# A change to a kernel

A Trainium2 kernel in raw Bass. Each change is traced through the code before it is run; then its result is given, and at the end why.

## The inputs

From the reference program:

~~~python
kernel_name = 'mk_decoder_postln_d1_seqx_r8_e80d7c'
~~~

The reference program's inputs, by name, type and shape:

~~~text
x: float32 [8, 256, 128]
ctx_1024: float32 [8, 256, 128]
L0_attn_ln_scale: float32 [128]
L0_attn_ln_bias: float32 [128]
L0_attn_qkv_kernel: float32 [128, 3, 1024]
L0_attn_out_kernel: float32 [1024, 128]
L0_xattn_Wq: float32 [128, 128]
L0_xattn_Wk: float32 [128, 128]
L0_xattn_Wv: float32 [128, 128]
L0_xattn_gru_wih: float32 [384, 128]
L0_xattn_gru_whh: float32 [384, 128]
L0_xattn_gru_bih: float32 [384]
L0_xattn_gru_bhh: float32 [384]
L0_xattn_slot_norm_w: float32 [128]
L0_xattn_input_norm_w: float32 [128]
L0_ffn_w_g: float32 [128, 8]
L0_ffn_c_fc: float32 [8, 128, 512]
L0_ffn_c_proj: float32 [8, 512, 128]
~~~

## The kernel

This version passes the check below. Parts that the changes do not touch are left out, as marked.

~~~python
from contextlib import ExitStack
import concourse.bass as bass
from concourse import mybir
F32 = mybir.dt.float32
BF16 = mybir.dt.bfloat16
I32 = mybir.dt.int32
U32 = mybir.dt.uint32
ALU = mybir.AluOpType
ACT = mybir.ActivationFunctionType
AX = mybir.AxisListType
P = 128
B8 = 8
S, B, D = 8, 256, 128
N = S * B
T = N // P
H, DH = 16, 64
HP = H // 2
SG = 4
GL = T // SG
QB = 32
ITERS = 3
E, TOPK, F = 8, 2, 512
CAP = int(TOPK * 1.25 * N / E)
CAP += CAP % 2
CT = CAP // P
NT = E * CT
FC = F // P
NOWHERE = 1 << 20
OFF = -1.0e30
NEG_INF = -1.0e9
LN_EPS, RMS_EPS, SUM_EPS, OUT_EPS = 1e-6, 1e-6, 1e-6, 1e-5
def build(nc, x, ctx_in, ln_scale, ln_bias, qkv_w, out_w, Wq, Wk, Wv, wih, whh, bih, bhh,
          slot_w, input_w, w_g, c_fc, c_proj, out):
    with ExitStack() as ctx:
        def sb(name, shape, dt=F32):
            return ctx.enter_context(nc.sbuf_tensor(name, shape, dt))
        def sem(name):
            return ctx.enter_context(nc.semaphore(name))
        ps = ctx.enter_context(nc.psum_tensor("ps", [P, 8, 512], F32))
        xg = sb("xg", [P, T, D])
        ctx_t = sb("ctx_t", [P, T, D])
        wqkv = sb("wqkv", [P, 3 * H * DH])
        wo = sb("wo", [P, HP, D])
        x1T = sb("x1T", [P, N])
        x1n = sb("x1n", [P, T, D])
# ... lines 46 to 48 left out
        ident = sb("ident", [P, P])
# ... lines 50 to 52 left out
        before = sb("before", [P, P], BF16)
        zeros = sb("zeros", [P, 8 * D])
        lnv = sb("lnv", [P, 8])
        st = sb("st", [P, T, 6])
        mv = sb("mv", [P, T, 2])
        var = sb("var", [P, T])
        rs = sb("rs", [P, T])
        rt = sb("rt", [P, T])
        xn = sb("xn", [P, GL, D])
        lnT = sb("lnT", [P, GL * P])
        pool_a = sb("pool_a", [P, HP * 512])
        pool_k = sb("pool_k", [P, HP * GL * 2 * P])
# ... lines 65 to 76 left out
        w_nat = sb("w_nat", [P, 9, D])
        w_kq = sb("w_kq", [P, D])
        w_v = sb("w_v", [P, D])
        w_ih = sb("w_ih", [P, 3 * D])
        w_hh = sb("w_hh", [P, 3 * D])
        b_rows = sb("b_rows", [3, 2, 3 * D])
        b_sum = sb("b_sum", [3, 4 * D])
        b_part = sb("b_part", [3, 4 * D])
        b_cut = sb("b_cut", [3, 4 * D], BF16)
        bias = sb("bias", [P, 4 * D], BF16)
        wg = sb("wg", [P, E])
        cfc = sb("cfc", [P, 2, F])
        cpr = sb("cpr", [P, 2, FC, D])
        c_st = sb("c_st", [P, T, 6])
        c_mv = sb("c_mv", [P, T, 2])
        c_r = sb("c_r", [P, T])
        sq = sb("sq", [P, T])
        r_h = sb("r_h", [P, T])
        cT = pool_a[:, 0:N]
        snh = pool_a[:, N:N + 4 * 512].rearrange("p (r n) -> p r n", r=4)
        at = [0]
        def carve(pool, n):
            at[0] += n
            assert at[0] <= pool.shape[1], at[0]
            return pool[:, at[0] - n:at[0]]
# ... lines 102 to 107 left out
        sn = carve(pool_k, 512).rearrange("p (r t d) -> p r t d", r=2, t=2)
        tmp = carve(pool_k, 256).rearrange("p (t d) -> p t d", t=2)
        tmp2 = carve(pool_k, 256).rearrange("p (t d) -> p t d", t=2)
        sq_out = carve(pool_k, 256)
        n_mx = sb("n_mx", [P, 2, 2])
        den = sb("den", [P, 2, 2])
        r_sum = sb("r_sum", [P, 2])
# ... lines 115 to 123 left out
        part = [xg, ctx_t]
# ... lines 125 to 158 left out
        x2_rows = nc.dram_tensor("x2_rows", [N, D], F32, kind="Internal").ap()
        results = nc.dram_tensor("results", [TOPK * N, D], F32, kind="Internal").ap()
        ld_x, ld_x_rest, ld_ctx, ld_w, ld_wo, ld_vec = (sem(n) for n in ("ld_x", "ld_x_rest", "ld_ctx", "ld_w", "ld_wo", "ld_vec"))
        consts = sem("consts")
        zeroed = sem("zeroed")
        dve_link = sem("dve_link")
        xn_ready = sem("xn_ready")
        b0_full, b0_free = sem("b0_full"), sem("b0_free")
        b1_full, b1_free_dve, b1_free_act = sem("b1_full"), sem("b1_free_dve"), sem("b1_free_act")
        o_full, o_free = sem("o_full"), sem("o_free")
        s_full0, s_full1, s_free0, s_free1 = sem("s_full0"), sem("s_full1"), sem("s_free0"), sem("s_free1")
        shifted, exped, probs, spread = sem("shifted"), sem("exped"), sem("probs"), sem("spread")
        pv0, pv1, ctx0, ctx1 = sem("pv0"), sem("pv1"), sem("ctx0"), sem("ctx1")
        ld_small, ld_bias, ld_in = sem("ld_small"), sem("ld_bias"), sem("ld_in")
        turned_w, w_done_dve, w_done_act = sem("turned_w"), sem("w_done_dve"), sem("w_done_act")
        c_scaled, c_rs = sem("c_scaled"), sem("c_rs")
        cT_full, cT_free, kq_full, kq_free, v_full, v_free = (sem(n) for n in ("cT_full", "cT_free", "kq_full", "kq_free", "v_full", "v_free"))
        x1_ready, x1T_full, x1T_free, h0_full, h0_free, x1n_ready = (sem(n) for n in (
            "x1_ready", "x1T_full", "x1T_free", "h0_full", "h0_free", "x1n_ready"))
# ... lines 178 to 198 left out
        def b0_item(sg, k):
            return B0_ITEMS * sg + k
        def b1_item(sg, k):
            return B1_ITEMS * sg + k
        def wait(eng, s, value):
            if not (isinstance(value, int) and value <= 0):
                eng.wait_ge(s, value)
        BLOCKS = ITERS * B8
        @block.sync
        def _(sp):
            def load_tokens(g0, g1, loaded):
# ... lines 210 to 255 left out
        def _(pool):
# ... lines 257 to 278 left out
            pool.iota(iota_i[:, :], pattern=[[1, E]], base=0, channel_multiplier=0).then_inc(consts, 1)
            pool.iota(row_i[:, :], pattern=[[P, TOPK * T]], base=1, channel_multiplier=1).then_inc(consts, 1)
            pool.iota(iota_pi[:, :], pattern=[[1, P]], base=0, channel_multiplier=0).then_inc(consts, 1)
            pool.wait_ge(c_rs, 1)
            for g in range(4):
                rows4 = ctx_t[:, 4 * g:4 * g + 4, :]
                pool.tensor_tensor(rows4, rows4, c_r[:, 4 * g:4 * g + 4].unsqueeze(2).to_broadcast([P, 4, D]), ALU.mult
                                   ).then_inc(c_scaled, 1)
            pool.wait_ge(h0_free, 4)
            pool.tensor_copy(x1n[:, :, :], h[:, :, :]).then_inc(x1n_ready, 1)
            pool.wait_ge(h_ready, BLOCKS)
            pool.memset(hot_hi[:, :, 2 * NT:P], 0.0).then_inc(padded, 1)
            pool.wait_ge(hi_ready, 1)
# ... lines 292 to 319 left out
        def _(pe):
            def turn_tokens(sg):
                pe.wait_ge(xn_ready, sg + 1)
                wait(pe, b0_free, b0_item(sg, 0))
                for g in range(GL):
                    last = pe.transpose(ps[:, 0, g * P:(g + 1) * P], xn[:, g, :], ident[:, :])
                last.then_inc(b0_full, 1)
# ... lines 327 to 345 left out
            def scores(sg, first, g):
                n = GL * sg + g
                if g == 0:
                    pe.wait_ge(b0_free, b0_item(sg, 1 + HP))
                    pe.wait_ge(b1_free_dve, b1_item(sg, HP))
                    pe.wait_ge(b1_free_act, HP * sg + HP)
                for half in range(2):
                    if not (first and g == 0):
                        pe.wait_ge(s_free1 if half else s_free0, n)
                    for k in range(4):
                        hp = 4 * half + k
                        last = pe.matmul(ps[:, 2 + 2 * half + k // 2, (k % 2) * 256:(k % 2) * 256 + 256],
                                         qT[:, hp, g * P:(g + 1) * P],
                                         kz[:, hp, g, :, :].rearrange("p z n -> p (z n)"), start=True, stop=True)
                    last.then_inc(s_full1 if half else s_full0, 1)
            def weigh(sg, g, first):
                n = GL * sg + g
                pe.wait_ge(spread, n + 1)
                pe.wait_ge(b0_free, b0_item(sg, 2 + HP + g))
                pe.wait_ge(b1_free_dve, b1_item(sg, HP + 1 + g))
                for half in range(2):
                    if not (first and g == 0):
                        pe.wait_ge(ctx1 if half else ctx0, n)
                        if half == 1:
                            pe.wait_ge(o_free, n)
                    for hd in range(8 * half, 8 * half + 8):
                        lo = (hd % 2) * DH
                        last = pe.matmul(ps[lo:lo + DH, 6 + half, (hd // 2 % 4) * P:(hd // 2 % 4 + 1) * P],
                                         v[:, g, hd * DH:(hd + 1) * DH], pbd[:, g % 2, hd, :],
                                         start=True, stop=True)
                    last.then_inc(pv1 if half else pv0, 1)
            def output(n):
                pe.wait_ge(ld_wo, 16)
                pe.wait_ge(ctx0, n + 1)
                pe.wait_ge(ctx1, n + 1)
                for hp in range(HP):
                    last = pe.matmul(ps[:, 7, 0:P], ctxT[:, hp, :], wo[:, hp, :], start=(hp == 0), stop=(hp == HP - 1))
                last.then_inc(o_full, 1)
            def supergroup(sg, first, final):
                project(sg)
                if not first:
                    weigh(sg - 1, 2, False)
                scores(sg, first, 0)
                if not first:
                    output(GL * sg - 2)
                    weigh(sg - 1, 3, False)
                scores(sg, first, 1)
                if not first:
                    output(GL * sg - 1)
                values(sg)
                weigh(sg, 0, first)
                scores(sg, first, 2)
                if not final:
                    turn_tokens(sg + 1)
                output(GL * sg)
                weigh(sg, 1, first)
                scores(sg, first, 3)
                output(GL * sg + 1)
            pe.wait_ge(consts, 5)
            turn_tokens(0)
            pe.wait_ge(ld_w, 16)
            pe.wait_ge(zeroed, 4)
            supergroup(0, True, False)
            with pe.Fori(1, SG - 1) as sg:
                supergroup(sg, False, False)
            supergroup(SG - 1, False, True)
            weigh(SG - 1, 2, False)
            output(T - 2)
            weigh(SG - 1, 3, False)
            output(T - 1)
            pe.wait_ge(ld_small, 16 * 5)
            pe.wait_ge(s_free0, T)
            pe.wait_ge(s_free1, T)
            pe.matmul(ps[:, 2, 0:P], w_nat[:, 1, :], w_nat[:, 0, :], start=True, stop=True)
            for k in range(2, 5):
                pe.transpose(ps[:, 2, (k - 1) * P:k * P], w_nat[:, k, :], ident[:, :])
            for k in range(5, 9):
                last = pe.transpose(ps[:, 3, (k - 5) * P:(k - 4) * P], w_nat[:, k, :], ident[:, :])
            last.then_inc(turned_w, 1)
            pe.wait_ge(w_done_dve, 4)
            for q in range(4):
                pe.wait_ge(c_scaled, q + 1)
                for k in range(4):
                    last = pe.transpose(ps[:, 2 + q, k * P:(k + 1) * P], ctx_t[:, 4 * q + k, :], ident[:, :])
                last.then_inc(cT_full, 1)
            for q in range(4):
                pe.wait_ge(cT_free, q + 1)
                pe.matmul(ps[:, 2 + q, :], w_kq[:, :], cT[:, 512 * q:512 * q + 512], start=True, stop=True
                          ).then_inc(kq_full, 1)
            for q in range(4):
                pe.wait_ge(kq_free, q + 1)
                for k in range(4):
                    last = pe.matmul(ps[:, 2 + q, k * P:(k + 1) * P], cT[:, (4 * q + k) * P:(4 * q + k + 1) * P],
                                     w_v[:, :], start=True, stop=True)
                last.then_inc(v_full, 1)
            for q in range(4):
                pe.wait_ge(x1_ready, q + 1)
                if q > 1:
                    pe.wait_ge(v_free, q - 1)
                bank = (0, 1, 2, 3)[q]
                for k in range(4):
                    last = pe.transpose(ps[:, bank, k * P:(k + 1) * P], xg[:, 4 * q + k, :], ident[:, :])
                last.then_inc(x1T_full, 1)
            pe.wait_ge(x1T_free, 4)
            for q in range(4):
                if q < 2:
                    pe.wait_ge(v_free, q + 3)
                for k in range(4):
                    last = pe.transpose(ps[:, 4 + q, k * P:(k + 1) * P], x1T[:, (4 * q + k) * P:(4 * q + k + 1) * P],
                                        ident[:, :])
                last.then_inc(h0_full, 1)
            def turn_slots(n, b):
                pe.wait_ge(sn_ready, n + 1)
# ... lines 459 to 496 left out
            def step(n, k):
                if 0 <= k < BLOCKS:
                    turn_updates(n, k % 8)
                if 0 <= k + 3 < BLOCKS:
                    turn_slots(n + 3, (k + 3) % 8)
                if 0 <= k + 2 < BLOCKS:
                    score_slots(n + 2, (k + 2) % 8)
                if 0 <= k + 1 < BLOCKS:
                    update_slots(n + 1, (k + 1) % 8)
                if 0 <= k < BLOCKS:
                    gates(n, k % 8)
            pe.wait_ge(consts, 14)
            pe.wait_ge(h0_free, 4)
            pe.wait_ge(x1n_ready, 1)
            for k in range(-3, 3):
                step(k, k)
            with pe.Fori(0, ITERS - 1) as it:
# ... lines 514 to 581 left out
        def _(dve):
            links = [0]
            def link(ins, base=None):
                links[0] += 1
                ins.then_inc(dve_link, 1)
                dve.wait_ge(dve_link, links[0] if base is None else base + links[0])
            def rsqrt(base, a, y, t):
                link(dve.tensor_scalar(t.bitcast(I32), a.bitcast(I32), 1, None, ALU.logical_shift_right), base)
                link(dve.tensor_scalar(y.bitcast(I32), t.bitcast(I32), -1.0, float(0x5F3759DF), ALU.mult, ALU.add), base)
                for _ in range(3):
                    link(dve.tensor_tensor(t, y, y, ALU.mult), base)
                    link(dve.scalar_tensor_tensor(t, t, -0.5, a, ALU.mult, ALU.mult), base)
                    link(dve.scalar_tensor_tensor(y, t, 1.5, y, ALU.add, ALU.mult), base)
            def stats(g0, g1, src, eps):
                if src is not None:
                    for g in range(g0, g1):
                        last = dve.bn_stats(st[:, g, :], src[:, g, :])
                    link(last)
                for g in range(g0, g1):
                    last = dve.bn_aggr(mv[:, g, :], st[:, g, :])
                link(last)
                link(dve.tensor_scalar(var[:, g0:g1], mv[:, g0:g1, 1], eps, None, ALU.add))
                rsqrt(None, var[:, g0:g1], rs[:, g0:g1], rt[:, g0:g1])
# ... lines 605 to 612 left out
            def key_low(sg, hp):
                dve.wait_ge(b1_full, b1_item(sg, hp) + 1)
                dve.tensor_copy(kz[0:DH, hp, :, 0, :], ps[0:DH, 1, :].rearrange("p (g n) -> p g n", g=GL)
                                ).then_inc(b1_free_dve, 1)
            def value_high(sg, g):
                dve.wait_ge(b1_full, b1_item(sg, HP + g) + 1)
                dve.tensor_copy(v[:, g, 512:1024], ps[:, 1, :]).then_inc(b1_free_dve, 1)
            def diagonal(n, g, base):
                dve.wait_ge(s_full0, n + 1)
                src = ps[:, 2:4, :].rearrange("p b (h k) -> p (b h) k", h=4)
                for q in range(4):
                    r = slice(QB * q, QB * q + QB)
                    last = dve.tensor_tensor(sc[r, g % 2, 0:8, :], src[r, :, QB * q:QB * q + QB],
                                             mask[r, :].unsqueeze(1).to_broadcast([QB, 8, QB]), ALU.add)
                last.then_inc(s_free0, 1)
            def mask_high(n, g, base):
                dve.wait_ge(s_free1, n + 1)
                hi = sc[:, g % 2, 8:16, :]
                link(dve.tensor_tensor(hi, hi, mask[:, :].unsqueeze(1).to_broadcast([P, 8, QB]), ALU.add), base)
            def shift(n, g, base):
                link(dve.tensor_reduce(mx[:, :], sc[:, g % 2, :, :], AX.X, ALU.max), base)
                dve.tensor_tensor(sc[:, g % 2, :, :], sc[:, g % 2, :, :],
                                  mx[:, :].unsqueeze(2).to_broadcast([P, H, QB]), ALU.subtract).then_inc(shifted, 1)
            def divide(n, g, base):
                dve.wait_ge(exped, n + 1)
                link(dve.tensor_reduce(sm[:, :], pc[:, g % 2, :, :], AX.X, ALU.add), base)
                link(dve.reciprocal(sm[:, :], sm[:, :]), base)
                link(dve.tensor_tensor(pc[:, g % 2, :, :], pc[:, g % 2, :, :],
                                       sm[:, :].unsqueeze(2).to_broadcast([P, H, QB]), ALU.mult), base)
            def turn_blocks(n, g, reuse):
                if reuse:
                    dve.wait_ge(spread, n - 1)
                dve.transpose(pt[:, g % 2, :, :].rearrange("p h k -> p (h k)"),
                              pc[:, g % 2, :, :].rearrange("p h k -> p (h k)")).then_inc(probs, 1)
            def context_high(n):
                dve.wait_ge(pv1, n + 1)
                dve.tensor_copy(ctxT[:, 4:8, :], ps[:, 7, :].rearrange("p (h n) -> p h n", h=4)).then_inc(ctx1, 1)
            def residual(n):
                dve.wait_ge(o_full, n + 1)
                row = xg[:, n, :]
                dve.tensor_tensor(row, row, ps[:, 7, 0:P], ALU.add).then_inc(o_free, 1)
                dve.wait_ge(o_free, n + 1)
                dve.bn_stats(st[:, n, :], row)
            def supergroup(sg, first, final, base):
                for hp in range(HP):
                    key_low(sg, hp)
# ... lines 659 to 667 left out
                            divide(GL * sg - 1, 3, base)
                        if hp == 3:
                            turn_blocks(GL * sg - 1, 3, True)
                if first:
                    stats(GL, T, None, LN_EPS)
                else:
                    context_high(GL * sg - 2)
# ... lines 675 to 694 left out
                context_high(GL * sg)
                if first:
                    dve.wait_ge(ld_ctx, 16)
                for g in range(GL):
                    dve.bn_stats(c_st[:, GL * sg + g, :], ctx_t[:, GL * sg + g, :])
                diagonal(GL * sg + 2, 2, base)
                mask_high(GL * sg + 2, 2, base)
                residual(GL * sg)
                shift(GL * sg + 2, 2, base)
                divide(GL * sg + 2, 2, base)
                turn_blocks(GL * sg + 2, 2, True)
                context_high(GL * sg + 1)
                diagonal(GL * sg + 3, 3, base)
                mask_high(GL * sg + 3, 3, base)
                shift(GL * sg + 3, 3, base)
# ... lines 710 to 720 left out
            PER = 5 * GL
# ... lines 722 to 728 left out
            turn_blocks(T - 1, 3, True)
            context_high(T - 2)
            residual(T - 2)
            context_high(T - 1)
            residual(T - 1)
            dve.wait_ge(ld_in, 32)
            dve.wait_ge(turned_w, 1)
            for dst, src, sc1 in ((w_kq[:, :], ps[:, 2, 0:P], lnv[:, 3:4]), (w_v[:, :], ps[:, 2, P:2 * P], lnv[:, 3:4])):
                dve.tensor_scalar(dst, src, sc1, None, ALU.mult).then_inc(w_done_dve, 1)
            dve.tensor_copy(w_ih[:, D:3 * D], ps[:, 2, 2 * P:4 * P])
            dve.tensor_copy(w_ih[:, 0:D], ps[:, 3, 0:P]).then_inc(w_done_dve, 1)
            dve.tensor_copy(w_hh[:, :], ps[:, 3, P:4 * P]).then_inc(w_done_dve, 1)
            for g in range(T):
                last = dve.bn_aggr(c_mv[:, g, :], c_st[:, g, :])
            link(last)
            link(dve.tensor_tensor(var[:, :], c_mv[:, :, 0], c_mv[:, :, 0], ALU.mult))
            link(dve.scalar_tensor_tensor(var[:, :], var[:, :], RMS_EPS, c_mv[:, :, 1], ALU.add, ALU.add))
            rsqrt(None, var[:, :], c_r[:, :], rt[:, :])
            dve.tensor_copy(rt[:, :], c_r[:, :]).then_inc(c_rs, 1)
            for g in range(T):
                last = dve.bn_aggr(mv[:, g, :], st[:, g, :])
            link(last)
            link(dve.tensor_scalar(var[:, :], mv[:, :, 1], OUT_EPS, None, ALU.add))
            rsqrt(None, var[:, :], rs[:, :], rt[:, :])
            for g in range(T):
                last = dve.tensor_scalar(xg[:, g, :], xg[:, g, :], mv[:, g, 0:1], rs[:, g:g + 1], ALU.subtract, ALU.mult)
                if g % 4 == 3:
                    last.then_inc(x1_ready, 1)
            for q in range(4):
                dve.wait_ge(v_full, q + 1)
                dve.tensor_copy(vp[:, 4 * q:4 * q + 4, :], ps[:, 2 + q, :].rearrange("p (t d) -> p t d", t=4)
                                ).then_inc(v_free, 1)
            dve.wait_ge(ld_bias, 112)
            dve.tensor_copy(b_sum[:, 0:D], b_rows[:, 0, 2 * D:3 * D])
            dve.tensor_tensor(b_sum[:, D:3 * D], b_rows[:, 0, 0:2 * D], b_rows[:, 1, 0:2 * D], ALU.add)
            link(dve.tensor_copy(b_sum[:, 3 * D:4 * D], b_rows[:, 1, 2 * D:3 * D]))
            dve.wait_ge(consts, 14)
            link(dve.tensor_copy(b_cut[:, :], b_sum[:, :]))
            link(dve.tensor_scalar(b_part[:, :], b_cut[:, :], ident[0:3, 0:1], None, ALU.mult))
            for k in (1, 2):
                link(dve.tensor_tensor(b_sum[:, :], b_sum[:, :], b_cut[:, :], ALU.subtract))
                link(dve.tensor_copy(b_cut[:, :], b_sum[:, :]))
                link(dve.scalar_tensor_tensor(b_part[:, :], b_cut[:, :], ident[0:3, k:k + 1], b_part[:, :],
                                              ALU.mult, ALU.add))
            link(dve.tensor_copy(bias[0:3, :], b_part[:, :]))
            def squares(b):
                for t in (2 * b, 2 * b + 1):
                    last = dve.tensor_tensor_reduce(sq_out[:, t % 2 * D:t % 2 * D + D], h[:, t, :], h[:, t, :], 1.0, 0.0, ALU.mult, ALU.add,
                                                    sq[:, t:t + 1])
                return last
            def slot_scale(t0, t1, base):
                link(dve.tensor_scalar(var[:, t0:t1], sq[:, t0:t1], 1.0 / D, RMS_EPS, ALU.mult, ALU.add), base)
                rsqrt(base, var[:, t0:t1], r_h[:, t0:t1], rt[:, t0:t1])
# ... lines 782 to 811 left out
            def blend(n, b, base, final):
# ... lines 813 to 817 left out
                dve.scalar_tensor_tensor(hb, tmp2, 0.5, nb, ALU.mult, ALU.add).then_inc(h_ready, 1)
                if not final:
                    dve.wait_ge(h_ready, n + 1)
                    link(squares(b), base)
            def step(n, k, base):
                if 0 <= k - 1:
                    candidate(n - 1, (k - 1) % 8, base)
                if 0 <= k + 2 < BLOCKS:
                    maxima(n + 2, (k + 2) % 8)
                if 0 <= k - 1:
                    blend(n - 1, (k - 1) % 8, base, k - 1 >= BLOCKS - 8)
                    if (k - 1) % 4 == 3 and k - 1 < BLOCKS - 8:
                        b = (k - 1) % 8
                        slot_scale(2 * (b - 3), 2 * b + 2, base)
                if 0 <= k + 1 < BLOCKS:
                    scale_updates(n + 1, (k + 1) % 8, base)
                if 0 <= k + 2 < BLOCKS:
                    scale_values(n + 2, (k + 2) % 8, base)
                if 0 <= k + 4 < BLOCKS:
                    normalise_slots(n + 4, (k + 4) % 8)
            dve.wait_ge(h0_free, 4)
            for b in range(B8):
                link(squares(b))
            slot_scale(0, T, None)
            for k in range(-4, 3):
                step(k, k, None)
            done = links[0]
            PER_IT = 8 * (2 + 2 + 1 + 1 + 1) + 2 * 12
# ... lines 846 to 876 left out
            QN = TOPK * T
# ... lines 878 to 961 left out
        def _(act):
# ... lines 963 to 976 left out
            def diagonal(n, g, reuse):
                act.wait_ge(s_full1, n + 1)
                if reuse:
                    act.wait_ge(shifted, n - 1)
                src = ps[:, 4:6, :].rearrange("p b (h k) -> p (b h) k", h=4)
                for q in range(4):
                    r = slice(QB * q, QB * q + QB)
                    last = act.activation(sc[r, g % 2, 8:16, :], src[r, :, QB * q:QB * q + QB], ACT.Copy)
                last.then_inc(s_free1, 1)
            def exponent(n, g, reuse):
                act.wait_ge(shifted, n + 1)
                if reuse:
                    act.wait_ge(probs, n - 1)
                act.activation(pc[:, g % 2, :, :], sc[:, g % 2, :, :], ACT.Exp, scale=float(DH) ** -0.5
                               ).then_inc(exped, 1)
            def expand(n, g, reuse, quadrants=range(4)):
                act.wait_ge(probs, n + 1)
                if reuse:
                    act.wait_ge(pv1, n - 1)
                for q in quadrants:
                    r = slice(QB * q, QB * q + QB)
                    last = act.activation(pbd[r, g % 2, :, QB * q:QB * q + QB], pt[r, g % 2, :, :], ACT.Copy)
                if 3 in quadrants:
                    last.then_inc(spread, 1)
            def context_low(n):
                act.wait_ge(pv0, n + 1)
                act.activation(ctxT[:, 0:4, :], ps[:, 6, :].rearrange("p (h n) -> p h n", h=4), ACT.Copy
                               ).then_inc(ctx0, 1)
            def supergroup(sg, first, final):
                for hp in range(HP):
                    query(sg, hp)
                    key_high(sg, hp)
                    if not first:
                        if hp == 1:
                            exponent(GL * sg - 1, 3, True)
                        if hp in (4, 5, 6):
                            expand(GL * sg - 1, 3, True, ((0,), (1, 2), (3,))[hp - 4])
                if not first:
                    context_low(GL * sg - 2)
                diagonal(GL * sg, 0, not first)
                exponent(GL * sg, 0, not first)
                if not first:
                    context_low(GL * sg - 1)
                expand(GL * sg, 0, not first)
                diagonal(GL * sg + 1, 1, not first)
                value_low(sg, 0)
                value_low(sg, 1)
                exponent(GL * sg + 1, 1, not first)
                value_low(sg, 2)
                value_low(sg, 3)
                context_low(GL * sg)
                expand(GL * sg + 1, 1, not first)
                diagonal(GL * sg + 2, 2, True)
                if not final:
                    turned(sg + 1)
                exponent(GL * sg + 2, 2, True)
                context_low(GL * sg + 1)
                expand(GL * sg + 2, 2, True)
                diagonal(GL * sg + 3, 3, True)
            act.dma_start(lnv[:, 2:3], slot_w.rearrange("(p a) -> p a", a=1)).then_inc(ld_in, 16)
            act.dma_start(lnv[:, 3:4], input_w.rearrange("(p a) -> p a", a=1)).then_inc(ld_in, 16)
            act.dma_start(lnv[:, 0:1], ln_scale.rearrange("(p a) -> p a", a=1)).then_inc(ld_vec, 16)
# ... lines 1039 to 1045 left out
            with act.Fori(1, SG - 1) as sg:
                supergroup(sg, False, False)
            supergroup(SG - 1, False, True)
            exponent(T - 1, 3, True)
            expand(T - 1, 3, True)
            context_low(T - 2)
            context_low(T - 1)
            for q in range(4):
                act.wait_ge(cT_full, q + 1)
                act.activation(cT[:, 512 * q:512 * q + 512], ps[:, 2 + q, :], ACT.Copy).then_inc(cT_free, 1)
            act.wait_ge(w_done_act, 1)
            for q in range(4):
                act.wait_ge(kq_full, q + 1)
                act.activation(kq[:, 512 * q:512 * q + 512], ps[:, 2 + q, :], ACT.Copy, scale=lnv[:, 4:5]
                               ).then_inc(kq_free, 1)
            for q in range(4):
                act.wait_ge(x1T_full, q + 1)
                for g in range(4):
                    base = (4 * q + g) * 16
                    last = act.activation(x1T[:, :].rearrange("p (s b) -> p s b", s=S)[:, :, base:base + 16],
                                          ps[:, q, g * P:(g + 1) * P].rearrange("p (l s) -> p s l", s=S), ACT.Copy)
                last.then_inc(x1T_free, 1)
            for q in range(4):
                act.wait_ge(h0_full, q + 1)
                act.activation(h[:, 4 * q:4 * q + 4, :], ps[:, 4 + q, :].rearrange("p (t d) -> p t d", t=4), ACT.Copy
                               ).then_inc(h0_free, 1)
            def keep_turned(n, b):
                act.wait_ge(t12_full, n + 1)
                act.activation(snh[:, b % 4, :], ps[:, 0, :], ACT.Copy).then_inc(snh_ready, 1)
# ... lines 1075 to 1093 left out
            def step(n, k):
                if 0 <= k < BLOCKS:
                    keep_updates(n, k % 8)
                if 0 <= k - 1:
                    half_tanh(n - 1, (k - 1) % 8)
                if 0 <= k + 3 < BLOCKS:
                    keep_turned(n + 3, (k + 3) % 8)
                if 0 <= k - 1:
                    new_tanh(n - 1, (k - 1) % 8)
                if 0 <= k + 2 < BLOCKS:
                    exponents(n + 2, (k + 2) % 8)
# ... lines 1105 to 1129 left out
_INS = ['x', 'ctx_1024', 'L0_attn_ln_scale', 'L0_attn_ln_bias', 'L0_attn_qkv_kernel', 'L0_attn_out_kernel',
# ... lines 1131 to 1133 left out
def kernel(**inputs):
# ... lines 1135 to 1139 left out
    for name in _INS:
        a = np.ascontiguousarray(inputs[name])
        arrays[f"in_{name}"] = a
        args.append(nc.dram_tensor(f"in_{name}", a.shape, mybir.dt.from_np(a.dtype), kind="ExternalInput").ap())
    args.append(nc.dram_tensor("out", (S, B, D), F32, kind="ExternalOutput").ap())
# ... lines 1145 to 1148 left out
~~~

## The check

Each version is built for the chip and then run in the instruction-level simulator with its race detector on. The run must end, and the outputs must be finite and agree with the reference within bounds. A version can fail by a data race, a semaphore race, a deadlock, NaN or inf, wrong values, a read of memory that it has not written, or a refusal by the build. The simulator fills memory that was never written with NaN and refuses most reads of bytes that still belong to an earlier tile. The race detector takes semaphore waits and drains, with what follows from them, as order. Queue order serves between TensorE's matmuls and transposes, except in the row-tile case below; on another engine it does not order a compute instruction's write after an earlier compute instruction's read, whatever the distance. It also counts as data races, when nothing orders them, two engines on one PSUM bank and 32-partition quadrant, reads included; two matmuls from different row tiles of one tiling mode into one bank and quadrant; and two Pool instructions in which different Q7 cores both read or both write the same 16 partitions, the cores being counted from each operand's start partition. A wait on an engine's compute instruction covers its earlier compute instructions. Most reads of SBUF or PSUM bytes last written under another tensor's name are refused, padding included.

## Change 1, to the kernel above

~~~diff
--- before.py
+++ after.py
@@ -80,8 +80,11 @@
         w_ih = sb("w_ih", [P, 3 * D])
         w_hh = sb("w_hh", [P, 3 * D])
         b_rows = sb("b_rows", [3, 2, 3 * D])
+        b_one = b_rows[:, :, :].rearrange("p a n -> p (a n)")[:, 0:4 * D]
         b_sum = sb("b_sum", [3, 4 * D])
         b_part = sb("b_part", [3, 4 * D])
+        c_var = sb("c_var", [P, T])
+        c_rt = sb("c_rt", [P, T])
         b_cut = sb("b_cut", [3, 4 * D], BF16)
         bias = sb("bias", [P, 4 * D], BF16)
         wg = sb("wg", [P, E])
@@ -92,7 +95,7 @@
         c_r = sb("c_r", [P, T])
         sq = sb("sq", [P, T])
         r_h = sb("r_h", [P, T])
-        cT = pool_a[:, 0:N]
+        cT = x1T[:, :]
         snh = pool_a[:, N:N + 4 * 512].rearrange("p (r n) -> p r n", r=4)
         at = [0]
         def carve(pool, n):
@@ -108,7 +111,7 @@
         sn = carve(pool_k, 512).rearrange("p (r t d) -> p r t d", r=2, t=2)
         tmp = carve(pool_k, 256).rearrange("p (t d) -> p t d", t=2)
         tmp2 = carve(pool_k, 256).rearrange("p (t d) -> p t d", t=2)
-        sq_out = carve(pool_k, 256)
+        sq_out = carve(pool_k, 8 * D)
         n_mx = sb("n_mx", [P, 2, 2])
         den = sb("den", [P, 2, 2])
         r_sum = sb("r_sum", [P, 2])
@@ -159,6 +162,8 @@
         x2_rows = nc.dram_tensor("x2_rows", [N, D], F32, kind="Internal").ap()
         results = nc.dram_tensor("results", [TOPK * N, D], F32, kind="Internal").ap()
         ld_x, ld_x_rest, ld_ctx, ld_w, ld_wo, ld_vec = (sem(n) for n in ("ld_x", "ld_x_rest", "ld_ctx", "ld_w", "ld_wo", "ld_vec"))
+        pool_link = sem("pool_link")
+        biases = sem("biases")
         consts = sem("consts")
         zeroed = sem("zeroed")
         dve_link = sem("dve_link")
@@ -203,6 +208,8 @@
         def wait(eng, s, value):
             if not (isinstance(value, int) and value <= 0):
                 eng.wait_ge(s, value)
+        def quarter(tiles, j):
+            return tiles[:, 8 * (j % 2) + j // 2:8 * (j % 2) + j // 2 + 7:2, :]
         BLOCKS = ITERS * B8
         @block.sync
         def _(sp):
@@ -279,13 +286,30 @@
             pool.iota(iota_i[:, :], pattern=[[1, E]], base=0, channel_multiplier=0).then_inc(consts, 1)
             pool.iota(row_i[:, :], pattern=[[P, TOPK * T]], base=1, channel_multiplier=1).then_inc(consts, 1)
             pool.iota(iota_pi[:, :], pattern=[[1, P]], base=0, channel_multiplier=0).then_inc(consts, 1)
+            def link(count, ins):
+                ins.then_inc(pool_link, 1)
+                pool.wait_ge(pool_link, count)
+            pool.wait_ge(ld_bias, 112)
+            pool.tensor_copy(b_sum[:, 0:D], b_rows[:, 0, 2 * D:3 * D]).then_inc(pool_link, 1)
+            pool.tensor_tensor(b_sum[:, D:3 * D], b_rows[:, 0, 0:2 * D], b_rows[:, 1, 0:2 * D], ALU.add).then_inc(pool_link, 1)
+            link(3, pool.tensor_copy(b_sum[:, 3 * D:4 * D], b_rows[:, 1, 2 * D:3 * D]))
+            link(4, pool.tensor_copy(b_cut[:, :], b_sum[:, :]))
+            pool.wait_ge(consts, 14)
+            link(5, pool.tensor_scalar(b_part[:, :], b_cut[:, :], ident[0:3, 0:1], None, ALU.mult))
+            for k in (1, 2):
+                link(4 * k + 2, pool.tensor_tensor(b_sum[:, :], b_sum[:, :], b_cut[:, :], ALU.subtract))
+                link(4 * k + 3, pool.tensor_copy(b_cut[:, :], b_sum[:, :]))
+                link(4 * k + 4, pool.tensor_scalar(b_one[:, :], b_cut[:, :], ident[0:3, k:k + 1], None, ALU.mult))
+                link(4 * k + 5, pool.tensor_tensor(b_part[:, :], b_part[:, :], b_one[:, :], ALU.add))
+            pool.tensor_copy(bias[0:3, :], b_part[:, :]).then_inc(biases, 1)
             pool.wait_ge(c_rs, 1)
             for g in range(4):
                 rows4 = ctx_t[:, 4 * g:4 * g + 4, :]
                 pool.tensor_tensor(rows4, rows4, c_r[:, 4 * g:4 * g + 4].unsqueeze(2).to_broadcast([P, 4, D]), ALU.mult
                                    ).then_inc(c_scaled, 1)
-            pool.wait_ge(h0_free, 4)
-            pool.tensor_copy(x1n[:, :, :], h[:, :, :]).then_inc(x1n_ready, 1)
+            for j in range(4):
+                pool.wait_ge(h0_free, j + 1)
+                pool.tensor_copy(quarter(x1n, j), quarter(h, j)).then_inc(x1n_ready, 1)
             pool.wait_ge(h_ready, BLOCKS)
             pool.memset(hot_hi[:, :, 2 * NT:P], 0.0).then_inc(padded, 1)
             pool.wait_ge(hi_ready, 1)
@@ -395,12 +419,44 @@
                 values(sg)
                 weigh(sg, 0, first)
                 scores(sg, first, 2)
-                if not final:
+                if final:
+                    turn_weights()
+                else:
                     turn_tokens(sg + 1)
                 output(GL * sg)
                 weigh(sg, 1, first)
                 scores(sg, first, 3)
                 output(GL * sg + 1)
+            def turn_weights():
+                pe.wait_ge(ld_small, 16 * 5)
+                pe.wait_ge(b0_free, b0_item(SG, 0))
+                pe.matmul(ps[:, 0, 0:P], w_nat[:, 1, :], w_nat[:, 0, :], start=True, stop=True)
+                for k in range(2, 5):
+                    last = pe.transpose(ps[:, 0, (k - 1) * P:k * P], w_nat[:, k, :], ident[:, :])
+                last.then_inc(turned_w, 1)
+                pe.wait_ge(b1_free_dve, b1_item(SG, 0))
+                for k in range(5, 9):
+                    last = pe.transpose(ps[:, 1, (k - 5) * P:(k - 4) * P], w_nat[:, k, :], ident[:, :])
+                last.then_inc(turned_w, 1)
+            def turn_context(q):
+                pe.wait_ge(c_scaled, q + 1)
+                if q < 2:
+                    pe.wait_ge(w_done_dve, 3)
+                    pe.wait_ge(w_done_act, 3)
+                else:
+                    pe.wait_ge(cT_free, q - 1)
+                for k in range(4):
+                    last = pe.transpose(ps[:, q % 2, k * P:(k + 1) * P], ctx_t[:, 4 * q + k, :], ident[:, :])
+                last.then_inc(cT_full, 1)
+            def turn_x1(q):
+                pe.wait_ge(x1_ready, q + 1)
+                if q < 2:
+                    pe.wait_ge(cT_free, q + 3)
+                else:
+                    pe.wait_ge(x1T_free, q - 1)
+                for k in range(4):
+                    last = pe.transpose(ps[:, q % 2, k * P:(k + 1) * P], xg[:, 4 * q + k, :], ident[:, :])
+                last.then_inc(x1T_full, 1)
             pe.wait_ge(consts, 5)
             turn_tokens(0)
             pe.wait_ge(ld_w, 16)
@@ -409,50 +465,41 @@
             with pe.Fori(1, SG - 1) as sg:
                 supergroup(sg, False, False)
             supergroup(SG - 1, False, True)
+            turn_context(0)
+            turn_context(1)
             weigh(SG - 1, 2, False)
+            turn_context(2)
+            turn_context(3)
             output(T - 2)
-            weigh(SG - 1, 3, False)
-            output(T - 1)
-            pe.wait_ge(ld_small, 16 * 5)
-            pe.wait_ge(s_free0, T)
-            pe.wait_ge(s_free1, T)
-            pe.matmul(ps[:, 2, 0:P], w_nat[:, 1, :], w_nat[:, 0, :], start=True, stop=True)
-            for k in range(2, 5):
-                pe.transpose(ps[:, 2, (k - 1) * P:k * P], w_nat[:, k, :], ident[:, :])
-            for k in range(5, 9):
-                last = pe.transpose(ps[:, 3, (k - 5) * P:(k - 4) * P], w_nat[:, k, :], ident[:, :])
-            last.then_inc(turned_w, 1)
-            pe.wait_ge(w_done_dve, 4)
             for q in range(4):
-                pe.wait_ge(c_scaled, q + 1)
-                for k in range(4):
-                    last = pe.transpose(ps[:, 2 + q, k * P:(k + 1) * P], ctx_t[:, 4 * q + k, :], ident[:, :])
-                last.then_inc(cT_full, 1)
-            for q in range(4):
+                pe.wait_ge(s_free1 if q >= 2 else s_free0, T)
+                pe.wait_ge(w_done_dve, 3)
                 pe.wait_ge(cT_free, q + 1)
                 pe.matmul(ps[:, 2 + q, :], w_kq[:, :], cT[:, 512 * q:512 * q + 512], start=True, stop=True
                           ).then_inc(kq_full, 1)
+            weigh(SG - 1, 3, False)
+            turn_x1(0)
+            turn_x1(1)
             for q in range(4):
                 pe.wait_ge(kq_free, q + 1)
                 for k in range(4):
                     last = pe.matmul(ps[:, 2 + q, k * P:(k + 1) * P], cT[:, (4 * q + k) * P:(4 * q + k + 1) * P],
                                      w_v[:, :], start=True, stop=True)
                 last.then_inc(v_full, 1)
-            for q in range(4):
-                pe.wait_ge(x1_ready, q + 1)
-                if q > 1:
-                    pe.wait_ge(v_free, q - 1)
-                bank = (0, 1, 2, 3)[q]
+                if q == 1:
+                    output(T - 1)
+            turn_x1(2)
+            for j in range(4):
+                if j == 2:
+                    turn_x1(3)
+                pe.wait_ge(x1T_free, 2 + 2 * (j // 2))
+                if j < 2:
+                    pe.wait_ge(v_free, j + 3)
+                else:
+                    pe.wait_ge(o_free, T)
                 for k in range(4):
-                    last = pe.transpose(ps[:, bank, k * P:(k + 1) * P], xg[:, 4 * q + k, :], ident[:, :])
-                last.then_inc(x1T_full, 1)
-            pe.wait_ge(x1T_free, 4)
-            for q in range(4):
-                if q < 2:
-                    pe.wait_ge(v_free, q + 3)
-                for k in range(4):
-                    last = pe.transpose(ps[:, 4 + q, k * P:(k + 1) * P], x1T[:, (4 * q + k) * P:(4 * q + k + 1) * P],
-                                        ident[:, :])
+                    t = 2 * (4 * (j % 2) + k) + j // 2
+                    last = pe.transpose(ps[:, 4 + j, k * P:(k + 1) * P], x1T[:, t * P:(t + 1) * P], ident[:, :])
                 last.then_inc(h0_full, 1)
             def turn_slots(n, b):
                 pe.wait_ge(sn_ready, n + 1)
@@ -505,9 +552,8 @@
                     update_slots(n + 1, (k + 1) % 8)
                 if 0 <= k < BLOCKS:
                     gates(n, k % 8)
-            pe.wait_ge(consts, 14)
+            pe.wait_ge(biases, 1)
             pe.wait_ge(h0_free, 4)
-            pe.wait_ge(x1n_ready, 1)
             for k in range(-3, 3):
                 step(k, k)
             with pe.Fori(0, ITERS - 1) as it:
@@ -585,10 +631,12 @@
                 links[0] += 1
                 ins.then_inc(dve_link, 1)
                 dve.wait_ge(dve_link, links[0] if base is None else base + links[0])
-            def rsqrt(base, a, y, t):
-                link(dve.tensor_scalar(t.bitcast(I32), a.bitcast(I32), 1, None, ALU.logical_shift_right), base)
-                link(dve.tensor_scalar(y.bitcast(I32), t.bitcast(I32), -1.0, float(0x5F3759DF), ALU.mult, ALU.add), base)
-                for _ in range(3):
+            def rsqrt(base, a, y, t, guess=True, steps=3):
+                if guess:
+                    link(dve.tensor_scalar(t.bitcast(I32), a.bitcast(I32), 1, None, ALU.logical_shift_right), base)
+                    link(dve.tensor_scalar(y.bitcast(I32), t.bitcast(I32), -1.0, float(0x5F3759DF), ALU.mult, ALU.add),
+                         base)
+                for _ in range(steps):
                     link(dve.tensor_tensor(t, y, y, ALU.mult), base)
                     link(dve.scalar_tensor_tensor(t, t, -0.5, a, ALU.mult, ALU.mult), base)
                     link(dve.scalar_tensor_tensor(y, t, 1.5, y, ALU.add, ALU.mult), base)
@@ -652,7 +700,19 @@
                 row = xg[:, n, :]
                 dve.tensor_tensor(row, row, ps[:, 7, 0:P], ALU.add).then_inc(o_free, 1)
                 dve.wait_ge(o_free, n + 1)
-                dve.bn_stats(st[:, n, :], row)
+                return dve.bn_stats(st[:, n, :], row)
+            def context_scale(part):
+                if part < 2:
+                    for g in range(part * T // 2, (part + 1) * T // 2):
+                        last = dve.bn_aggr(c_mv[:, g, :], c_st[:, g, :])
+                    link(last)
+                elif part == 2:
+                    link(dve.tensor_tensor(c_var[:, :], c_mv[:, :, 0], c_mv[:, :, 0], ALU.mult))
+                    link(dve.scalar_tensor_tensor(c_var[:, :], c_var[:, :], RMS_EPS, c_mv[:, :, 1], ALU.add, ALU.add))
+                    rsqrt(None, c_var[:, :], c_r[:, :], c_rt[:, :], True, 1)
+                else:
+                    rsqrt(None, c_var[:, :], c_r[:, :], c_rt[:, :], False, 2)
+                    dve.tensor_copy(c_rt[:, :], c_r[:, :]).then_inc(c_rs, 1)
             def supergroup(sg, first, final, base):
                 for hp in range(HP):
                     key_low(sg, hp)
@@ -668,6 +728,8 @@
                             divide(GL * sg - 1, 3, base)
                         if hp == 3:
                             turn_blocks(GL * sg - 1, 3, True)
+                    if final and hp >= 4:
+                        context_scale(hp - 4)
                 if first:
                     stats(GL, T, None, LN_EPS)
                 else:
@@ -695,14 +757,24 @@
                 context_high(GL * sg)
                 if first:
                     dve.wait_ge(ld_ctx, 16)
-                for g in range(GL):
-                    dve.bn_stats(c_st[:, GL * sg + g, :], ctx_t[:, GL * sg + g, :])
+                if not final:
+                    for g in range(GL):
+                        dve.bn_stats(c_st[:, GL * sg + g, :], ctx_t[:, GL * sg + g, :])
                 diagonal(GL * sg + 2, 2, base)
                 mask_high(GL * sg + 2, 2, base)
                 residual(GL * sg)
                 shift(GL * sg + 2, 2, base)
                 divide(GL * sg + 2, 2, base)
                 turn_blocks(GL * sg + 2, 2, True)
+                if first:
+                    for g in range(T - GL, T):
+                        dve.bn_stats(c_st[:, g, :], ctx_t[:, g, :])
+                if final:
+                    dve.wait_ge(ld_in, 32)
+                    dve.wait_ge(turned_w, 1)
+                    dve.tensor_scalar(w_kq[:, :], ps[:, 0, 0:P], lnv[:, 3:4], None, ALU.mult).then_inc(w_done_dve, 1)
+                    dve.tensor_scalar(w_v[:, :], ps[:, 0, P:2 * P], lnv[:, 3:4], None, ALU.mult).then_inc(w_done_dve, 1)
+                    dve.tensor_copy(w_ih[:, D:3 * D], ps[:, 0, 2 * P:4 * P]).then_inc(w_done_dve, 1)
                 context_high(GL * sg + 1)
                 diagonal(GL * sg + 3, 3, base)
                 mask_high(GL * sg + 3, 3, base)
@@ -729,53 +801,25 @@
             turn_blocks(T - 1, 3, True)
             context_high(T - 2)
             residual(T - 2)
+            def first_norm(g0, g1):
+                stats(g0, g1, None, OUT_EPS)
+                for g in range(g0, g1):
+                    last = dve.tensor_scalar(xg[:, g, :], xg[:, g, :], mv[:, g, 0:1], rs[:, g:g + 1],
+                                             ALU.subtract, ALU.mult)
+                    if g % 4 == 3:
+                        last.then_inc(x1_ready, 1)
+            first_norm(0, T - GL)
             context_high(T - 1)
-            residual(T - 1)
-            dve.wait_ge(ld_in, 32)
-            dve.wait_ge(turned_w, 1)
-            for dst, src, sc1 in ((w_kq[:, :], ps[:, 2, 0:P], lnv[:, 3:4]), (w_v[:, :], ps[:, 2, P:2 * P], lnv[:, 3:4])):
-                dve.tensor_scalar(dst, src, sc1, None, ALU.mult).then_inc(w_done_dve, 1)
-            dve.tensor_copy(w_ih[:, D:3 * D], ps[:, 2, 2 * P:4 * P])
-            dve.tensor_copy(w_ih[:, 0:D], ps[:, 3, 0:P]).then_inc(w_done_dve, 1)
-            dve.tensor_copy(w_hh[:, :], ps[:, 3, P:4 * P]).then_inc(w_done_dve, 1)
-            for g in range(T):
-                last = dve.bn_aggr(c_mv[:, g, :], c_st[:, g, :])
-            link(last)
-            link(dve.tensor_tensor(var[:, :], c_mv[:, :, 0], c_mv[:, :, 0], ALU.mult))
-            link(dve.scalar_tensor_tensor(var[:, :], var[:, :], RMS_EPS, c_mv[:, :, 1], ALU.add, ALU.add))
-            rsqrt(None, var[:, :], c_r[:, :], rt[:, :])
-            dve.tensor_copy(rt[:, :], c_r[:, :]).then_inc(c_rs, 1)
-            for g in range(T):
-                last = dve.bn_aggr(mv[:, g, :], st[:, g, :])
-            link(last)
-            link(dve.tensor_scalar(var[:, :], mv[:, :, 1], OUT_EPS, None, ALU.add))
-            rsqrt(None, var[:, :], rs[:, :], rt[:, :])
-            for g in range(T):
-                last = dve.tensor_scalar(xg[:, g, :], xg[:, g, :], mv[:, g, 0:1], rs[:, g:g + 1], ALU.subtract, ALU.mult)
-                if g % 4 == 3:
-                    last.then_inc(x1_ready, 1)
             for q in range(4):
                 dve.wait_ge(v_full, q + 1)
                 dve.tensor_copy(vp[:, 4 * q:4 * q + 4, :], ps[:, 2 + q, :].rearrange("p (t d) -> p t d", t=4)
                                 ).then_inc(v_free, 1)
-            dve.wait_ge(ld_bias, 112)
-            dve.tensor_copy(b_sum[:, 0:D], b_rows[:, 0, 2 * D:3 * D])
-            dve.tensor_tensor(b_sum[:, D:3 * D], b_rows[:, 0, 0:2 * D], b_rows[:, 1, 0:2 * D], ALU.add)
-            link(dve.tensor_copy(b_sum[:, 3 * D:4 * D], b_rows[:, 1, 2 * D:3 * D]))
-            dve.wait_ge(consts, 14)
-            link(dve.tensor_copy(b_cut[:, :], b_sum[:, :]))
-            link(dve.tensor_scalar(b_part[:, :], b_cut[:, :], ident[0:3, 0:1], None, ALU.mult))
-            for k in (1, 2):
-                link(dve.tensor_tensor(b_sum[:, :], b_sum[:, :], b_cut[:, :], ALU.subtract))
-                link(dve.tensor_copy(b_cut[:, :], b_sum[:, :]))
-                link(dve.scalar_tensor_tensor(b_part[:, :], b_cut[:, :], ident[0:3, k:k + 1], b_part[:, :],
-                                              ALU.mult, ALU.add))
-            link(dve.tensor_copy(bias[0:3, :], b_part[:, :]))
-            def squares(b):
-                for t in (2 * b, 2 * b + 1):
-                    last = dve.tensor_tensor_reduce(sq_out[:, t % 2 * D:t % 2 * D + D], h[:, t, :], h[:, t, :], 1.0, 0.0, ALU.mult, ALU.add,
-                                                    sq[:, t:t + 1])
-                return last
+                if q == 2:
+                    link(residual(T - 1))
+                    first_norm(T - GL, T)
+            def squares(t, i):
+                return dve.tensor_tensor_reduce(sq_out[:, i * D:i * D + D], h[:, t, :], h[:, t, :], 1.0, 0.0,
+                                                ALU.mult, ALU.add, sq[:, t:t + 1])
             def slot_scale(t0, t1, base):
                 link(dve.tensor_scalar(var[:, t0:t1], sq[:, t0:t1], 1.0 / D, RMS_EPS, ALU.mult, ALU.add), base)
                 rsqrt(base, var[:, t0:t1], r_h[:, t0:t1], rt[:, t0:t1])
@@ -818,12 +862,15 @@
                 dve.scalar_tensor_tensor(hb, tmp2, 0.5, nb, ALU.mult, ALU.add).then_inc(h_ready, 1)
                 if not final:
                     dve.wait_ge(h_ready, n + 1)
-                    link(squares(b), base)
+                    squares(2 * b, 0)
+                    link(squares(2 * b + 1, 1), base)
             def step(n, k, base):
                 if 0 <= k - 1:
                     candidate(n - 1, (k - 1) % 8, base)
                 if 0 <= k + 2 < BLOCKS:
                     maxima(n + 2, (k + 2) % 8)
+                if k == 1:
+                    dve.wait_ge(x1n_ready, 4)
                 if 0 <= k - 1:
                     blend(n - 1, (k - 1) % 8, base, k - 1 >= BLOCKS - 8)
                     if (k - 1) % 4 == 3 and k - 1 < BLOCKS - 8:
@@ -835,9 +882,11 @@
                     scale_values(n + 2, (k + 2) % 8, base)
                 if 0 <= k + 4 < BLOCKS:
                     normalise_slots(n + 4, (k + 4) % 8)
-            dve.wait_ge(h0_free, 4)
-            for b in range(B8):
-                link(squares(b))
+            for half in range(2):
+                dve.wait_ge(h0_free, 2 * half + 2)
+                for t in range(half, T, 2):
+                    last = squares(t, t // 2)
+                link(last)
             slot_scale(0, T, None)
             for k in range(-4, 3):
                 step(k, k, None)
@@ -1032,6 +1081,10 @@
                 exponent(GL * sg + 2, 2, True)
                 context_low(GL * sg + 1)
                 expand(GL * sg + 2, 2, True)
+                if final:
+                    act.wait_ge(turned_w, 2)
+                    act.activation(w_ih[:, 0:D], ps[:, 1, 0:P], ACT.Copy).then_inc(w_done_act, 1)
+                    act.activation(w_hh[:, :], ps[:, 1, P:4 * P], ACT.Copy).then_inc(w_done_act, 1)
                 diagonal(GL * sg + 3, 3, True)
             act.dma_start(lnv[:, 2:3], slot_w.rearrange("(p a) -> p a", a=1)).then_inc(ld_in, 16)
             act.dma_start(lnv[:, 3:4], input_w.rearrange("(p a) -> p a", a=1)).then_inc(ld_in, 16)
@@ -1046,29 +1099,35 @@
             with act.Fori(1, SG - 1) as sg:
                 supergroup(sg, False, False)
             supergroup(SG - 1, False, True)
+            def keep_context(q):
+                act.wait_ge(cT_full, q + 1)
+                act.activation(cT[:, 512 * q:512 * q + 512], ps[:, q % 2, :], ACT.Copy).then_inc(cT_free, 1)
             exponent(T - 1, 3, True)
+            keep_context(0)
+            keep_context(1)
+            context_low(T - 2)
             expand(T - 1, 3, True)
-            context_low(T - 2)
-            context_low(T - 1)
-            for q in range(4):
-                act.wait_ge(cT_full, q + 1)
-                act.activation(cT[:, 512 * q:512 * q + 512], ps[:, 2 + q, :], ACT.Copy).then_inc(cT_free, 1)
+            keep_context(2)
+            keep_context(3)
             act.wait_ge(w_done_act, 1)
             for q in range(4):
                 act.wait_ge(kq_full, q + 1)
                 act.activation(kq[:, 512 * q:512 * q + 512], ps[:, 2 + q, :], ACT.Copy, scale=lnv[:, 4:5]
                                ).then_inc(kq_free, 1)
+            context_low(T - 1)
+            act.wait_ge(v_full, 4)
             for q in range(4):
                 act.wait_ge(x1T_full, q + 1)
                 for g in range(4):
                     base = (4 * q + g) * 16
                     last = act.activation(x1T[:, :].rearrange("p (s b) -> p s b", s=S)[:, :, base:base + 16],
-                                          ps[:, q, g * P:(g + 1) * P].rearrange("p (l s) -> p s l", s=S), ACT.Copy)
+                                          ps[:, q % 2, g * P:(g + 1) * P].rearrange("p (l s) -> p s l", s=S), ACT.Copy)
                 last.then_inc(x1T_free, 1)
-            for q in range(4):
-                act.wait_ge(h0_full, q + 1)
-                act.activation(h[:, 4 * q:4 * q + 4, :], ps[:, 4 + q, :].rearrange("p (t d) -> p t d", t=4), ACT.Copy
-                               ).then_inc(h0_free, 1)
+                if q % 2 == 1:
+                    for j in (q - 1, q):
+                        act.wait_ge(h0_full, j + 1)
+                        act.activation(quarter(h, j), ps[:, 4 + j, :].rearrange("p (t d) -> p t d", t=4), ACT.Copy
+                                       ).then_inc(h0_free, 1)
             def keep_turned(n, b):
                 act.wait_ge(t12_full, n + 1)
                 act.activation(snh[:, b % 4, :], ps[:, 0, :], ACT.Copy).then_inc(snh_ready, 1)
~~~

### Trace

1. Inventory, in diff order.
   - Buffers: `b_one` is the first 512 columns of `b_rows`; `c_var` and `c_rt` are new (128 bytes per partition together); `cT` moves from `pool_a` to `x1T`; `sq_out` grows from 256 to 1024 columns; semaphores `pool_link` and `biases`; helper `quarter`.
   - Pool: bias arithmetic moves here from DVE; the `x1n` copy becomes four quarters.
   - PE: `turn_weights` enters the final supergroup on banks 0/1; `turn_context` and `turn_x1` alternate banks 0/1; kq, v and h0 are reordered; waits on `consts` 14 and `x1n_ready` are replaced.
   - DVE: `rsqrt` is splittable; `context_scale` runs in the final supergroup; last `c_st` rows move to the first; `first_norm` runs in two parts; `squares` is regrouped; `x1n_ready` 4 at k == 1.
   - ACT: copies `w_ih`/`w_hh` parts; evacuations are reordered.

2. Pool biases. Three copies/adds each increment, and `link(3, ...)` waits for 3. Then 4 and 5; k=1 gives 6, 7, 8, 9; k=2 gives 10, 11, 12, 13. Every count matches. `b_one` overwrites `b_rows` at 8, after its readers finished at 3. All operands start at partition 0 with three rows in SBUF, so only core 0 holds data, and waits separate dependent steps. No PSUM operand reaches Pool. `ident[0:3, k:k+1]` is read after `consts` 14. The old fused op is split into multiply and add with the same row selection. Who issues the `ld_bias` loads is left out; printed lines show no reverse dependence.

3. Does PE lose `consts` 14? `biases` comes after Pool's own wait on 14, so it carries that order. DVE's removed waits on 14 and `ld_bias` reach later consumers through PE products; left-out readers are not guessed at.

4. Can `turn_weights` overwrite live banks? Bank 0 waits for `b0_item(SG, 0)`, the full count, as the final supergroup has no further `turn_tokens`. Bank 1 waits only for `b1_free_dve` at `b1_item(SG, 0)`. Might ACT's `key_high` still be reading? `scores(sg, first, 0)` already waited for `b1_free_act` at `HP * sg + HP`, and the later value items in bank 1 are freed by `value_high` on DVE. Closed.
   `turned_w` 1 covers bank 0 for DVE; 2 covers bank 1 for ACT. Both increments are PE's, and matmuls complete in order.

5. Before `turn_context(0)` and `(1)`, PE waits `w_done_dve` 3 and `w_done_act` 3. DVE has exactly three increments. ACT has two new ones plus the earlier one that the old wait on 1 needed; its line is left out. If it sits on ACT's early queue, strict FIFO makes 1 the first and 3 the last. q=2 waits `cT_free` 1, q=3 waits 2: bank reuse is covered.

6. Context statistics. `c_st` rows 12..15 are written in the first supergroup, 0..11 in sg 0..2, all after `ld_ctx`. Linked DVE operations follow before `bn_aggr`. Parts 0 and 1 fill `c_mv` 0..7 and 8..15; part 2 does the guess and one step, part 3 two steps: three as before. Separate `c_var`/`c_rt` avoid sharing `var`/`rt`. `c_rs` follows all `c_st` reads of `ctx_t`, so Pool's in-place scaling is ordered. The None-based links depend on the left-out setup of the final call; the old tail's None-based links show that a global count is restored after the loop, though the exact line is hidden.

7. Does the end of attention deadlock? PE: contexts 0,1; weigh 14; contexts 2,3; output 14; kq; weigh 15; x1 0,1; v. ACT: exponent 15; keep 0,1; `context_low(14)`; expand 15; keep 2,3; kq; `context_low(15)`; wait `v_full` 4.
   Contexts 2,3 need only `cT_free` 1,2. Expand 15 needs `pv1` 14, before weigh 14. Output 14 needs `ctx0` 15 and `ctx1` 15, supplied after weigh 14. Weigh 15 needs `spread` 16 and `o_free` 15; `residual(14)` precedes `first_norm(0, 12)`. DVE's `context_high(15)` then needs weigh 15, which PE issues before x1. Output 15, after v q=1, needs `context_low(15)`, which ACT reaches before waiting for `v_full` 4. No cycle.

8. Banks 2..5: kq q=0,1 wait `s_free0` 16 and q=2,3 wait `s_free1` 16; v waits `kq_free`; `vp` reads `v_full`. If `kq` overlays `kz`, `kq_full` follows all scores in PE completion order. Carve lines are partly left out; the `sq_out` sum (seen parts: 512+256+256+1024) cannot be formed fully.

9. `cT` in `x1T`: ACT writes x1T only after `v_full` 4, when all kq and v reads are complete. The tensor name is the same, and hidden users of `x1T` are not guessed at.

10. x1 order. `x1_ready` rises at g=3, 7, 11, then 15 after `link(residual(T - 1))`, which also covers row 14's `bn_stats`. x1 q=0,1 wait `cT_free` 3,4; q=2,3 wait `x1T_free` 1,2. ACT's q=0,1 writes cover b 0..127, that is columns `s*256 + b`, the even 128-column tiles. PE j=0 reads 0,2,4,6; j=1 reads 8,10,12,14, after `x1T_free` 2. j=2,3 read 1,3,5,7 and 9,11,13,15 after 4. ACT's q=2,3 writes hit odd tiles only, so they do not cross j=0,1 reads.
    ACT after q=1 waits `h0_full` 2, which PE gives before `turn_x1(3)`; x1 q=2 is already issued. Closed.
    Banks 4,5 wait `v_free` 3,4. Bank 6 was freed through `ctx0` 16 in output 15; bank 7 waits `o_free` 16.

11. `quarter(h, j)` gives the same tile sets. Slices 0:7:2, 8:15:2, 1:8:2 and 9:16:2 each hold four tiles, in bounds. DVE squares on even tiles wait `h0_free` 2, odd ones 4; scratch slots t//2 are 0..7, with a link before reuse. The squares in `blend` still make one link, so `PER_IT` stands.

12. Is h overwritten while Pool still copies it? PE no longer waits for `x1n_ready`, but the first `blend` is at k == 1, after `dve.wait_ge(x1n_ready, 4)`; that step is in the prologue `range(-4, 3)`. `candidate` precedes the wait and is partly left out, but the printed h write is in `blend`.

13. No fault is established. The riskiest access is `x1T` serving as `cT` and then as transposed x1; `act.wait_ge(v_full, 4)` and the even/odd tile split close it. Residual risk lies in hidden aliases, the carve total and the final link base. The forecast is a pass.

Verdict before the run: it passes the check (chance of passing: 79 in 100).

### Result

The version passed the check.

## Why change 1 passed

A near version failed with a data race:

~~~text
RaceCondition: Single-core race (core 0)
WRITE(pool_k) without proper synchronization with prior op WRITE(pool_k) which is DVE instruction #459, but this WRITE is only synchronized with DVE instructions through #458.
Prior Instruction I-3187 : DVE TENSOR_TENSOR_REDUCE wait:S[h0_free]>=2 out=[dt.float32@pool_k_set+5124:[[8192, 128], [1, 128]], dt.float32@sq_set:[[16, 128], [1, 1]]] in=[dt.float32@wqkv_set:[[3072, 128], [1, 128]], dt.float32@wqkv_set:[[3072, 128], [1, 128]], 0, 1] isa_opcode=174 verify=True op_name=TENSOR_TENSOR_REDUCE rd1_en=True subdim=0 shape=CustomDveShape.TTSS imm2=0.0 row=1 perf_max=0 stateful=False 
[cut]
~~~

From that version to this one:

~~~diff
--- before.py
+++ after.py
@@ -112,5 +112,5 @@
         tmp = carve(pool_k, 256).rearrange("p (t d) -> p t d", t=2)
         tmp2 = carve(pool_k, 256).rearrange("p (t d) -> p t d", t=2)
-        sq_out = carve(pool_k, 256)
+        sq_out = carve(pool_k, 8 * D)
         n_mx = sb("n_mx", [P, 2, 2])
         den = sb("den", [P, 2, 2])
@@ -818,6 +818,6 @@
                     link(residual(T - 1))
                     first_norm(T - GL, T)
-            def squares(t):
-                return dve.tensor_tensor_reduce(sq_out[:, t % 2 * D:t % 2 * D + D], h[:, t, :], h[:, t, :], 1.0, 0.0,
+            def squares(t, i):
+                return dve.tensor_tensor_reduce(sq_out[:, i * D:i * D + D], h[:, t, :], h[:, t, :], 1.0, 0.0,
                                                 ALU.mult, ALU.add, sq[:, t:t + 1])
             def slot_scale(t0, t1, base):
@@ -863,6 +863,6 @@
                 if not final:
                     dve.wait_ge(h_ready, n + 1)
-                    squares(2 * b)
-                    link(squares(2 * b + 1), base)
+                    squares(2 * b, 0)
+                    link(squares(2 * b + 1, 1), base)
             def step(n, k, base):
                 if 0 <= k - 1:
@@ -886,6 +886,6 @@
                 dve.wait_ge(h0_free, 2 * half + 2)
                 for t in range(half, T, 2):
-                    last = squares(t)
-            link(last)
+                    last = squares(t, t // 2)
+                link(last)
             slot_scale(0, T, None)
             for k in range(-4, 3):
~~~

The easiest place to break was the scratch output of the squares. DVE now takes tiles by parity, so a slot chosen by `t % 2` would send all eight tiles of a half to one 128-column slot with no wait between them. This version sets `sq_out = carve(pool_k, 8 * D)` and calls `squares(t, t // 2)`, giving slots 0 to 7 within a half. The second half reuses all eight, but `link(last)` now stands inside the loop, so the first half is complete before that.

The near version had two slots, `t % 2 * D`, and one link after both halves. Its message names two writes of `pool_k`. The prior one, DVE instruction #459, is a TENSOR_TENSOR_REDUCE carrying `wait:S[h0_free]>=2`, and the later write is ordered only through #458. The later instruction is cut. It is likely the next even tile's square, in the same slot.

The deciding rule comes from the message and the check: two DVE writes of the same bytes need a semaphore wait or an explicit drain between them, and queue position alone was not accepted. No printed line reads `sq_out`, so the near fault's effect on a chip is unclear (not run).

The trace in hindsight. Step 11 decided it: slots `t//2` are 0..7 "with a link before reuse", which is what the near version lacked.

Step 7, "Contexts 2,3 need only `cT_free` 1,2", is false: `turn_context` also waits `c_scaled` at 3 and 4. Pool meets these without needing weigh 14, so no cycle results.

Step 9, "ACT writes x1T only after `v_full` 4", is false of the buffer: `keep_context` writes `cT`, now `x1T`, earlier. The transposed x1 writes follow that wait.

Steps 4, 5, 6 and 8 rested partly on left-out lines: value evacuation, the earlier `w_done_act` increment, the final link base, and the carve total. The pass settles these for the checker.

To carry over. When a loop over tiles is reordered, recompute the scratch slot for every trip between two waits. An alternation such as `t % 2` collapses to one slot under a stride of 2, and DVE writes to it then need a semaphore wait or an explicit drain between them for this checker.
